# A change to a kernel

A Trainium2 kernel in Tile. Each change is traced through the code before it is run; then its result is given, and at the end why.

## The inputs

The reference program's inputs, by name, type and shape:

~~~text
L0_attn_hidden_states: float32 [8, 256, 256]
L0_attn_Wq: float32 [256, 256]
L0_attn_Wk: float32 [64, 256]
L0_attn_Wv: float32 [64, 256]
L0_attn_Wo: float32 [256, 256]
L0_ffn_gate_w: float32 [16, 256]
L0_ffn_expert_bias: float32 [16]
L0_ffn_w1: float32 [16, 256, 176]
L0_ffn_w2: float32 [16, 176, 256]
L0_ffn_w3: float32 [16, 256, 176]
L0_ffn_sw1: float32 [256, 352]
L0_ffn_sw2: float32 [352, 256]
L0_ffn_sw3: float32 [256, 352]
L0_c: float32 [8, 256]
L0_wmod: float32 [256, 1536]
~~~

## The kernel

This version passes the check below. Parts that the changes do not touch are left out, as marked.

~~~python
import math
from contextlib import ExitStack
import concourse.bass as bass
import concourse.tile as tile
from concourse import mybir
from concourse.masks import make_identity
from concourse._compat import with_exitstack
F32 = mybir.dt.float32
BF16 = mybir.dt.bfloat16
I32 = mybir.dt.int32
U32 = mybir.dt.uint32
AF = mybir.ActivationFunctionType
ALU = mybir.AluOpType
AX = mybir.AxisListType
PSUM = bass.MemoryType.PSUM
P = 128
B, S, HID = 8, 256, 256
NT = S // P
NK = HID // P
H, KV, D = 8, 2, 32
REP = H // KV
NH = H + 2 * KV
SW = 64
SCALAR = 256.0
QK_EPS = 1e-6
LN_EPS = 1e-5
SOFTCAP = 30.0
SIG_MIN = -87.0
E, INTER, NSH = 16, 176, 2
TOPK, G, TOPK_G = 4, 4, 2
EG = E // G
NE = E + NSH
NTOK = B * S
CAP = NTOK
MAXT = TOPK * NTOK // P + E - 1
W13 = 2 * INTER
HALF = INTER // 2
Q0 = P + SW
LIVE = P + Q0
HIDDEN = -16.0
ROW = HID + 2 * E
EARLY = 4
SH = NSH * INTER
SHC = [(c, min(P, SH - c)) for c in range(0, SH, P)]
WITHIN = "counts of tokens bound it: see MAXT and CAP"
ENG = mybir.EngineType
NOWHERE = float(1 << 20)
GROUPS = ((0, 1), (2, 3), (4, 5), (6,), (7,))
ORDERED = {ENG.PE, ENG.DVE, ENG.Activation}
BEHIND = mybir.DependencyInfo(mybir.DependencyClass.NoSync, mybir.DependencyReason.DATA)
# ... lines 51 to 69 left out
):
    nc = tc.nc
    const = ctx.enter_context(tc.tile_pool(name="const", bufs=1))
    keep = ctx.enter_context(tc.tile_pool(name="keep", bufs=B))
    mctx = ctx.enter_context(ExitStack())
    mp = mctx.enter_context(tc.tile_pool(name="modw", bufs=1, side="right"))
    c_sb = const.tile([B, HID], F32)
    nc.sync.dma_start(out=c_sb, in_=c_in)
    wmod_sb = mp.tile([P, NK, 6 * HID], F32)
    wmod_v = wmod.rearrange("(k p) n -> p k n", p=P)
    def load_mod(n):
        nc.sync.dma_start(
            out=wmod_sb[:, :, n * 512 : (n + 1) * 512], in_=wmod_v[:, :, n * 512 : (n + 1) * 512]
        )
    load_mod(0)
    xs = []
    for b in range(B):
        xs.append(keep.tile([P, NT, HID], F32, tag="x", name=f"x_{b}"))
    def load_x(b):
        nc.sync.dma_start(out=xs[b], in_=x_in[b].rearrange("(t p) d -> p t d", p=P))
    load_x(0)
    wqkv_sb = const.tile([P, NK, NH * D], F32)
    nc.sync.dma_start(out=wqkv_sb, in_=wqkvT.rearrange("(k p) n -> p k n", p=P))
    rope_sb = const.tile([P, NT, 2, D], F32)
    nc.sync.dma_start(out=rope_sb, in_=rope.rearrange("(t p) a d -> p t a d", p=P))
    load_x(1)
    for n in (1, 2):
        load_mod(n)
    wo_sb = const.tile([P, NK, HID], F32)
    nc.sync.dma_start(out=wo_sb, in_=woT.rearrange("(k p) n -> p k n", p=P))
    gw_sb = const.tile([P, NK, E], F32)
    nc.sync.dma_start(out=gw_sb, in_=gate_wT.rearrange("(k p) n -> p k n", p=P))
    bias_sb = const.tile([P, E], F32)
    nc.sync.dma_start(
        out=bias_sb,
        in_=expert_bias.rearrange("(o e) -> o e", o=1).to_broadcast([P, E]),
    )
    for b in range(2, B):
        load_x(b)
    ident = const.tile([P, P], F32)
    make_identity(nc, ident)
    nhalf = const.tile([P, NT * NH], F32)
    nc.gpsimd.memset(nhalf, -0.5)
    identb = const.tile([P, P], BF16)
    nc.gpsimd.tensor_copy(identb, ident)
    maskb = const.tile([P, LIVE], BF16)
    nc.gpsimd.memset(maskb, 0.0)
    for lo, n in ((0, P), (P, Q0)):
        nc.gpsimd.affine_select(
            out=maskb[:, lo : lo + n], in_=maskb[:, lo : lo + n], compare_op=ALU.is_ge, fill=HIDDEN,
            base=0, pattern=[[1, n]], channel_multiplier=-1,
        )
        nc.gpsimd.affine_select(
            out=maskb[:, lo : lo + n], in_=maskb[:, lo : lo + n], compare_op=ALU.is_ge, fill=HIDDEN,
            base=SW - 1, pattern=[[-1, n]], channel_multiplier=1,
        )
    pmask = const.tile([P, P], F32)
    nc.gpsimd.memset(pmask, -1.0)
    nc.scalar.activation(pmask, pmask, AF.Exp, scale=SOFTCAP)
    NPROB = 3
    probs = [const.tile([P, 2, P + S], F32, name=f"probs_{i}") for i in range(NPROB)]
    for pr in probs:
        nc.gpsimd.tensor_copy(
            pr[:, :, LIVE : P + S], pmask[:, 0 : S - Q0].unsqueeze(1).to_broadcast([P, 2, S - Q0])
        )
    lowG = const.tile([P, G, G], F32)
    nc.gpsimd.memset(lowG, 1.0)
    nc.gpsimd.affine_select(
        out=lowG, in_=lowG, compare_op=ALU.is_gt, fill=0.0,
        base=0, pattern=[[1, G], [-1, G]], channel_multiplier=0,
    )
    before = const.tile([P, P], F32)
    nc.gpsimd.memset(before, 1.0)
    nc.gpsimd.affine_select(
        out=before, in_=before, compare_op=ALU.is_gt, fill=0.0,
        base=0, pattern=[[1, P]], channel_multiplier=-1,
    )
    ones = const.tile([P, P], F32)
    nc.gpsimd.memset(ones, 1.0)
    mps_ctx = ctx.enter_context(ExitStack())
    mps = mps_ctx.enter_context(tc.tile_pool(name="modps", bufs=2, space=PSUM))
    st = const.tile([P, B, NT, 6], F32)
    mv = const.tile([P, B, NT, 2], F32)
    rs = const.tile([P, B, NT], F32)
    nmr = const.tile([P, B, NT], F32)
    def stats(b0, b1):
        for b in range(b0, b1):
            for t in range(NT):
                nc.vector.bn_stats(st[:, b, t, :], xs[b][:, t, :])
                nc.vector.bn_aggr(mv[:, b, t, :], st[:, b, t, :])
        nc.vector.tensor_scalar(rs[:, b0:b1], mv[:, b0:b1, :, 1], LN_EPS, None, ALU.add)
        n = (b1 - b0) * NT
        nc.gpsimd.tensor_tensor(
            rs[:, b0:b1], rs[:, b0:b1], nhalf[:, 0:n].rearrange("p (b t) -> p b t", t=NT), ALU.pow
        )
        nc.vector.scalar_tensor_tensor(
            nmr[:, b0:b1], mv[:, b0:b1, :, 0], -1.0, rs[:, b0:b1], ALU.mult, ALU.mult
        )
    gates = mp.tile([B, 2, HID], F32)
    modT = const.tile([P, 4, NK, B], F32)
    mod_sb = mp.tile([B, 6, HID], F32)
    pt = mps.tile([P, NK, B], F32, tag="pt", name="cT_ps")
    for k in range(NK):
        nc.tensor.transpose(pt[:, k, :], c_sb[:, k * P : (k + 1) * P], ident[:B, :B])
    cT = mp.tile([P, NK, B], F32)
    nc.vector.tensor_copy(cT, pt)
    sig = mp.tile([P, NK, B], F32)
    nc.vector.tensor_scalar(sig, cT, SIG_MIN, None, ALU.max)
    nc.scalar.activation(sig, sig, AF.Exp, scale=-1.0)
    nc.vector.tensor_scalar(sig, sig, 1.0, None, ALU.add)
    nc.vector.reciprocal(sig, sig)
    scT = mp.tile([P, NK, B], F32)
    nc.vector.tensor_tensor(scT, cT, sig, ALU.mult)
    stats(0, 1)
    mod_flat = mod_sb.rearrange("p a d -> p (a d)")
    def modulation(n):
        pm = mps.tile([B, 512], F32, tag="pm", name=f"mod_ps_{n}")
        for k in range(NK):
            nc.tensor.matmul(
                out=pm,
                lhsT=scT[:, k, :],
                rhs=wmod_sb[:, k, n * 512 : (n + 1) * 512],
                start=(k == 0),
                stop=(k == NK - 1),
            )
        nc.scalar.copy(mod_flat[:, n * 512 : (n + 1) * 512], pm)
    def columns(i, a):
        nc.vector.tensor_scalar(mod_sb[:, a + 1, :], mod_sb[:, a + 1, :], 1.0, None, ALU.add)
        pt2 = mps.tile([P, 2, NK, B], F32, tag="pt", name=f"modT_ps_{i}")
        for j in range(2):
            for k in range(NK):
                nc.tensor.transpose(
                    pt2[:, j, k, :], mod_sb[:, a + j, k * P : (k + 1) * P], ident[:B, :B]
                )
        nc.vector.tensor_copy(modT[:, i : i + 2], pt2)
    modulation(0)
    columns(0, 0)
    wv = wqkv_sb[:, :, (H + KV) * D :].rearrange("p k (h d) -> p k h d", d=D)
    wvm = mp.tile([P, NK, KV], F32)
    nc.vector.tensor_reduce(wvm, wv, AX.X, ALU.add)
    nc.vector.scalar_tensor_tensor(
        wv, wvm.unsqueeze(3).to_broadcast([P, NK, KV, D]), -1.0 / D, wv, ALU.mult, ALU.add
    )
    stats(1, 2)
    modulation(1)
    modulation(2)
    columns(2, 3)
    for i, a in enumerate((2, 5)):
        g = mod_sb[:, a, :]
        sgn = mp.tile([B, HID], F32, tag="sgn", name=f"sgn_{i}")
        nc.vector.tensor_scalar(sgn, g, 0.0, 2.0, ALU.is_ge, ALU.mult)
        mag = mp.tile([B, HID], F32, tag="mag", name=f"mag_{i}")
        nc.vector.scalar_tensor_tensor(mag, g, -1.0, g, ALU.mult, ALU.max)
        nc.vector.tensor_scalar(mag, mag, 0.25, None, ALU.max)
        nc.vector.scalar_tensor_tensor(gates[:, i, :], sgn, -1.0, mag, ALU.add, ALU.mult)
    gates_d = tc.dram_tile([2, B, HID], F32, name="gates_d")
    nc.sync.dma_start(out=gates_d.rearrange("a b d -> b a d"), in_=gates)
    def apart(ins, group):
        i = ins.ins if hasattr(ins, "ins") else ins
        if group in written:
            tc.declare_no_dep(i, group=group, reason="rows of their own")
        written.add(group)
        tc.add_to_no_dep_group(group, i)
    written = set()
    NB = NTOK // P
    acc = const.tile([P, E], F32)
    nc.vector.memset(acc, 0.0)
    first = const.tile([P, E], F32)
    nc.gpsimd.iota(
        first, pattern=[[CAP, E]], base=1, channel_multiplier=0,
        allow_small_or_imprecise_dtypes=True,
    )
    home = const.tile([P, NB], F32)
    for g in GROUPS:
        nc.gpsimd.iota(
            home[:, g[0] * NT : (g[-1] + 1) * NT], pattern=[[P - TOPK * NTOK, len(g) * NT]],
            base=g[0] * S - NTOK, channel_multiplier=1, allow_small_or_imprecise_dtypes=True,
        )
    tno = const.tile([E, MAXT], F32)
# ... lines 249 to 252 left out
    eno = const.tile([P, E], F32)
# ... lines 254 to 257 left out
    start = const.tile([E, 1], F32)
# ... lines 259 to 262 left out
    upto = const.tile([E, E], F32)
    nc.gpsimd.memset(upto, 1.0)
    nc.gpsimd.affine_select(
        out=upto, in_=upto, compare_op=ALU.is_ge, fill=0.0,
        base=0, pattern=[[1, E]], channel_multiplier=-1,
    )
    rows_d = tc.dram_tile([E * CAP + P, ROW], F32, name="rows_d")
    none = const.tile([P, ROW], F32)
    nc.gpsimd.memset(none[:, 0 : HID + E], 0.0)
    nc.gpsimd.memset(none[:, HID + E : ROW], NOWHERE)
    yt = tc.dram_tile([(TOPK * NTOK + MAXT * P), HID], F32, name="yt")
    apart_to = const.tile([P, MAXT], F32)
    nc.gpsimd.iota(
        apart_to, pattern=[[P, MAXT]], base=TOPK * NTOK, channel_multiplier=1,
        allow_small_or_imprecise_dtypes=True,
    )
    pno = const.tile([P, 1], F32)
    nc.gpsimd.iota(
        pno, pattern=[[0, 1]], base=0, channel_multiplier=1, allow_small_or_imprecise_dtypes=True,
    )
    mctx.close()
    mps_ctx.close()
    w13 = const.tile([P, NK, E, W13], F32)
    w2_sb = const.tile([HALF, 2, E, HID], F32)
    sw13_sb = const.tile([P, NK, 2, SH], F32)
    sw2_sb = const.tile([P, len(SHC), HID], F32)
    h2T = const.tile([P, NK, B, S], F32)
    def clear_rows():
        nc.sync.dma_start(
            out=rows_d[0 : E * CAP, :].rearrange("(e p) w -> p e w", e=E)[0:P],
            in_=none.unsqueeze(1).to_broadcast([P, E, ROW]),
        )
        nc.sync.dma_start(out=rows_d[E * CAP :, :], in_=none)
    def load_experts():
        for half, w in enumerate((sw1, sw3)):
            nc.sync.dma_start(
                out=sw13_sb[:, :, half, :], in_=w.rearrange("(k p) h -> p k h", p=P)
            )
        for i, (c, n) in enumerate(SHC):
            nc.sync.dma_start(out=sw2_sb[:n, i, :], in_=sw2[c : c + n, :])
        for e0 in range(0, E, EG):
            for half, w in enumerate((w1, w3)):
                for k in range(NK):
                    nc.sync.dma_start(
                        out=w13[:, k, e0 : e0 + EG, half * INTER : (half + 1) * INTER],
                        in_=w[e0 : e0 + EG, k * P : (k + 1) * P, :].rearrange("e p h -> p e h"),
                    )
        for i in range(2):
            nc.sync.dma_start(
                out=w2_sb[:, i], in_=w2[:, i * HALF : (i + 1) * HALF, :].rearrange("e p d -> p e d")
            )
    with ExitStack() as actx:
        actx.enter_context(tc.manual_schedule(engines=ORDERED))
        wk = actx.enter_context(tc.tile_pool(name="wk", bufs=2))
        ps_m = actx.enter_context(tc.tile_pool(name="ps_m", bufs=2, space=PSUM))
        ps_s = actx.enter_context(tc.tile_pool(name="ps_s", bufs=2, space=PSUM))
        ps_o = actx.enter_context(tc.tile_pool(name="ps_o", bufs=2, space=PSUM))
        def misc(name):
            return ps_m.tile([P, 512], F32, tag="mm", name=name)
        def transposed(src, name):
            pt = misc(f"pt_{name}").rearrange("p (k s) -> p k s", k=NK)
            for k in range(NK):
                for t in range(NT):
                    nc.tensor.transpose(
                        pt[:, k, t * P : (t + 1) * P], src[:, t, k * P : (k + 1) * P], ident
                    )
            return pt
        def modulate(dst, pt, i, b):
            for k in range(NK):
                nc.scalar.activation(
                    dst[:, k], pt[:, k], AF.Identity,
                    bias=modT[:, i, k, b : b + 1], scale=modT[:, i + 1, k, b : b + 1],
                )
        x1n, hTs, rs_q, qkvs, units, turned, pvs, ats, aTs, pws, x2n, pts, lgs, gas, hids, sqs, pays = (
            {} for _ in range(17)
        )
        puts = []
        powers = []
        def power(out, in_):
            powers.append(nc.gpsimd.tensor_tensor(out, in_, nhalf[:, 0 : in_.shape[-1]], ALU.pow))
        def put_some(n):
            for _ in range(min(n, len(puts))):
                put = puts.pop(0)()
                tc.add_manual_dep(
                    getattr(put, "ins", put), getattr(powers[-1], "ins", powers[-1]).name, BEHIND,
                    reason="powers first",
                )
        def norm_stage(b):
            xn = wk.tile([P, NT, HID], F32, tag="xn", name=f"xn_{b}")
            for t in range(NT):
                nc.scalar.activation(
                    xn[:, t, :], xs[b][:, t, :], AF.Identity,
                    bias=nmr[:, b, t : t + 1], scale=rs[:, b, t : t + 1],
                )
            x1n[b] = xn
        def turn_norm_stage(b):
            pt = transposed(x1n.pop(b), f"a{b}")
            hT = wk.tile([P, NK, S], F32, tag="hT", name=f"hT_{b}", bufs=1)
            modulate(hT, pt, 0, b)
            hTs[b] = hT
            ga = wk.tile([P, HID], F32, tag="ga", name=f"ga_{b}", bufs=3)
            nc.sync.dma_start(out=ga, in_=gates_d[0, b : b + 1, :].to_broadcast([P, HID]))
            gas[b] = ga
        def qkv_stage(b, t):
            hd = D // 2
            if t == 0:
                r = wk.tile([P, NT, H + KV, D], F32, tag="r", name=f"r_{b}", bufs=3)
                v = wk.tile([P, NT, KV, D], F32, tag="v", name=f"v_{b}", bufs=3)
                rs_q[b] = (r, v)
            r, v = rs_q[b]
            hT = hTs[b]
            pq = misc(f"pq_{b}_{t}")
            for k in range(NK):
                nc.tensor.matmul(
                    out=pq[:, 0 : NH * D],
                    lhsT=hT[:, k, t * P : (t + 1) * P],
                    rhs=wqkv_sb[:, k, :],
                    start=(k == 0),
                    stop=(k == NK - 1),
                )
            pqh = pq[:, 0 : NH * D].rearrange("p (h d) -> p h d", d=D)
            qk = pqh[:, 0 : H + KV, :]
            shape = [P, H + KV, D]
            nc.vector.tensor_tensor(
                r[:, t], qk, rope_sb[:, t, 0, :].unsqueeze(1).to_broadcast(shape), ALU.mult
            )
            rot = wk.tile([P, H + KV, D], F32, tag="rot", name=f"rot_{b}_{t}", bufs=1)
            for lo, hi in ((0, hd), (hd, 0)):
                nc.vector.tensor_tensor(
                    rot[:, :, lo : lo + hd], qk[:, :, hi : hi + hd],
                    rope_sb[:, t, 1, lo : lo + hd].unsqueeze(1).to_broadcast([P, H + KV, hd]),
                    ALU.mult,
                )
            nc.scalar.copy(v[:, t], pqh[:, H + KV : NH, :])
            nc.vector.tensor_tensor(r[:, t], r[:, t], rot, ALU.add)
        def centre_stage(b):
            r, v = rs_q[b]
            n = NT * (H + KV)
            rf = r.rearrange("p t h d -> p (t h) d")
            mean = wk.tile([P, n], F32, tag="mean", name=f"mean_{b}")
            nc.vector.tensor_reduce(mean, rf, AX.X, ALU.add)
            nc.vector.scalar_tensor_tensor(
                rf, mean.unsqueeze(2).to_broadcast([P, n, D]), -1.0 / D, rf, ALU.mult, ALU.add
            )
            m = NT * NH
            sq = wk.tile([P, m, D], F32, tag="sq", name=f"sq_{b}", bufs=1)
            nc.scalar.activation(sq[:, n:m, :], v.rearrange("p t h d -> p (t h) d"), AF.Square)
            nc.scalar.activation(sq[:, 0:n, :], rf, AF.Square)
            sqs[b] = sq
        def unit_stage(b):
            r, v = rs_q[b]
            sq = sqs.pop(b)
            rstd = wk.tile([P, NT * NH], F32, tag="rstd", name=f"rstd_{b}", bufs=3)
            nc.vector.tensor_reduce(rstd, sq, AX.X, ALU.add)
            nc.vector.tensor_scalar(rstd, rstd, D * QK_EPS, None, ALU.add)
            power(rstd, rstd)
            qkvs[b] = (r, v, rstd)
        def heads_stage(b):
            r, v, rstd = qkvs.pop(b)
            n = NT * (H + KV)
            rq = rstd[:, 0:n].rearrange("p (t h) -> p t h", t=NT)
            qn = wk.tile([P, NT, H, D], F32, tag="qn", name=f"qn_{b}", bufs=1)
            nc.vector.tensor_tensor(
                qn, r[:, :, 0:H, :],
                rq[:, :, 0:H].unsqueeze(3).to_broadcast([P, NT, H, D]), ALU.mult,
            )
            kn = wk.tile([P, NT, KV, REP, D], F32, tag="kn", name=f"kn_{b}", bufs=1)
            for t in range(NT):
                shape = [P, KV, REP, D]
                nc.vector.tensor_tensor(
                    kn[:, t], r[:, t, H : H + KV, :].unsqueeze(2).to_broadcast(shape),
                    rq[:, t, H : H + KV].unsqueeze(2).unsqueeze(3).to_broadcast(shape), ALU.mult,
                )
            va = wk.tile([P, NT, KV, D + 1], F32, tag="va", name=f"va_{b}", bufs=3)
            nc.gpsimd.memset(va[:, :, :, D : D + 1], 1.0)
            nc.vector.scalar_tensor_tensor(
                va[:, :, :, 0:D], v, math.sqrt(D),
                rstd[:, n:].rearrange("p (t h) -> p t h", t=NT).unsqueeze(3)
                .to_broadcast([P, NT, KV, D]), ALU.mult, ALU.mult,
            )
            units[b] = (qn, kn, va)
        def turn_stage(b):
            qn, kn, va = units.pop(b)
            qT = wk.tile([P, NK, S], F32, tag="qT", name=f"qT_{b}")
            kT = wk.tile([P, KV, S], F32, tag="kT", name=f"kT_{b}")
            pt = transposed(qn.rearrange("p t h d -> p t (h d)"), f"q{b}")
            nc.scalar.copy(qT, pt)
            pt = transposed(kn.rearrange("p t g r d -> p t (g r d)"), f"k{b}")
            nc.scalar.copy(kT, pt)
            turned[b] = (qT, kT, va)
        def scores(b, pr):
            qT, kT, va = turned[b]
            c = 2 * pr // REP
            ps = ps_s.tile([P, 2, 512], F32, tag="sc", name=f"sc_{b}_{pr}")
            for j in range(2):
                nc.tensor.matmul(
                    out=ps[:, j, 0:LIVE], lhsT=identb, rhs=maskb, start=True, stop=False,
                    skip_group_check=True,
                )
            for blk in range(2):
                for j in range(2):
                    r0 = ((2 * pr + j) % REP) * D
                    rows = slice(r0, r0 + D)
                    lo, n, q0 = ((P, Q0, 0), (0, P, P))[blk]
                    nc.tensor.matmul(
                        out=ps[:, j, lo : lo + n], lhsT=kT[rows, c, blk * P : (blk + 1) * P],
                        rhs=qT[rows, c, q0 : q0 + n], start=False, stop=True,
                        skip_group_check=True,
                    )
            th = probs[(4 * b + pr) % NPROB][:, :, 0:LIVE]
            nc.scalar.activation(
                th, ps[:, :, 0:LIVE], AF.Tanh, scale=SCALAR / math.sqrt(D) / SOFTCAP * D
            )
            nc.scalar.activation(th, th, AF.Exp, scale=SOFTCAP)
        def values(b, pr):
# ... lines 478 to 480 left out
            if pr % 2 == 0:
                pv = ps_o.tile([P, NT, REP, D + 1], F32, tag="pv", name=f"pv_{b}_{c}")
# ... lines 483 to 496 left out
        def average(b, c):
            pv = pvs.pop((b, c))
            if c == 0:
                ats[b] = wk.tile([P, NT, HID], F32, tag="at", name=f"at_{b}", bufs=1)
            at = ats[b][:, :, c * P : (c + 1) * P].rearrange("p t (h d) -> p t h d", d=D)
            rec = wk.tile([P, NT, REP], F32, tag="rec", name=f"rec_{b}_{c}")
            nc.vector.reciprocal(rec, pv[:, :, :, D])
            nc.vector.tensor_tensor(
                at, pv[:, :, :, 0:D], rec.unsqueeze(3).to_broadcast([P, NT, REP, D]), ALU.mult
            )
        def turn_average_stage(b):
            pts[b] = transposed(ats.pop(b), f"o{b}")
        def project_stage(b):
            aT = wk.tile([P, NK, S], F32, tag="aT", name=f"aT_{b}", bufs=1)
            nc.scalar.copy(aT, pts.pop(b))
            aTs[b] = aT
        def project_stage2(b):
            aT = aTs.pop(b)
            pw = misc(f"pw_{b}").rearrange("p (t d) -> p t d", t=NT)
            for t in range(NT):
                for k in range(NK):
                    nc.tensor.matmul(
                        out=pw[:, t, :], lhsT=aT[:, k, t * P : (t + 1) * P], rhs=wo_sb[:, k, :],
                        start=(k == 0), stop=(k == NK - 1),
                    )
            pws[b] = pw
        def residual_stage(b):
            ao = wk.tile([P, NT, HID], F32, tag="ao", name=f"ao_{b}", bufs=1)
            nc.vector.tensor_tensor(
                ao, pws.pop(b), gas.pop(b).unsqueeze(1).to_broadcast([P, NT, HID]), ALU.mult
            )
            nc.vector.tensor_tensor(xs[b], xs[b], ao, ALU.add)
            for t in range(NT):
                nc.vector.bn_stats(st[:, b, t, :], xs[b][:, t, :])
                nc.vector.bn_aggr(mv[:, b, t, :], st[:, b, t, :])
            nc.vector.tensor_scalar(rs[:, b], mv[:, b, :, 1], LN_EPS, None, ALU.add)
            power(rs[:, b], rs[:, b])
        def norm2_stage(b):
            xn = wk.tile([P, NT, HID], F32, tag="xn2", name=f"xn2_{b}", bufs=1)
            for t in range(NT):
                nc.vector.tensor_scalar(
                    xn[:, t, :], xs[b][:, t, :], mv[:, b, t, 0:1], rs[:, b, t : t + 1],
                    ALU.subtract, ALU.mult,
                )
            x2n[b] = xn
        def turn_norm2_stage(b):
            pts[b] = transposed(x2n.pop(b), f"f{b}")
        def modulate2_stage(b):
            modulate(h2T[:, :, b, :], pts.pop(b), 2, b)
        def gate_stage(b):
            pr = misc(f"pr_{b}")[:, 0 : NT * E].rearrange("p (t e) -> p t e", t=NT)
            for t in range(NT):
                for k in range(NK):
                    nc.tensor.matmul(
                        out=pr[:, t, :], lhsT=h2T[:, k, b, t * P : (t + 1) * P], rhs=gw_sb[:, k, :],
                        start=(k == 0), stop=(k == NK - 1),
                    )
            i = next(i for i, g in enumerate(GROUPS) if b in g)
            if b == GROUPS[i][0]:
                lgs[i] = wk.tile([P, 2 * NT, E], F32, tag="sg", name=f"sg_{i}", bufs=4)
            t0 = (b - GROUPS[i][0]) * NT
            nc.vector.tensor_scalar(lgs[i][:, t0 : t0 + NT], pr, SIG_MIN, None, ALU.max)
        def back_stage(b):
            i = next(i for i, g in enumerate(GROUPS) if b in g)
            if b == GROUPS[i][0]:
                pays[i] = wk.tile([P, 2 * NT, ROW], F32, tag="pay", name=f"pay_{i}", bufs=3)
            t0 = (b - GROUPS[i][0]) * NT
            pb = misc(f"pb_{b}").rearrange("p (t d) -> p t d", t=NT)
            for t in range(NT):
                for k in range(NK):
                    nc.tensor.transpose(
                        pb[:, t, k * P : (k + 1) * P], h2T[:, k, b, t * P : (t + 1) * P], ident
                    )
            nc.scalar.copy(pays[i][:, t0 : t0 + NT, 0:HID], pb)
        def shared_up(b0, i):
            c, n = SHC[i]
            if i == 0:
                hids[b0] = wk.tile([P, len(SHC), NT, S], F32, tag="hsh", name=f"hsh_{b0}", bufs=1)
            hsh = hids[b0]
            pus = ps_s.tile([P, 2, NT, S], F32, tag="sc", name=f"us_{b0}_{i}")
# ... lines 577 to 583 left out
            si = wk.tile([P, NT, S], F32, tag="qT", name=f"sis_{b0}_{i}")
            nc.scalar.activation(si[:n], pus[:n, 0], AF.Silu)
            nc.vector.tensor_tensor(hsh[:n, i], si[:n], pus[:n, 1], ALU.mult)
        def shared_down(b):
# ... lines 588 to 596 left out
            z = wk.tile([P, NT, HID], F32, tag="ao", name=f"z_{b}", bufs=1)
            gb = wk.tile([P, HID], F32, tag="gb", name=f"gb_{b}", bufs=1)
# ... lines 599 to 603 left out
        NX = 8 - TOPK
        GONE, NIL, DONE = -1e30, -2e30, -3e30
        masked = [const.tile([P, 2 * NT, E + NX], F32, name=f"masked_{i}") for i in range(2)]
        for m in masked:
            nc.vector.memset(m[:, :, E:], NIL)
        def route_stage(i):
            n = len(GROUPS[i]) * NT
            n0 = GROUPS[i][0] * NT
            def small(shape, tag):
                return wk.tile(
                    [P, 2 * NT, *shape], F32, tag=tag, name=f"{tag}_{i}", bufs=1
                )[:, 0:n]
# ... lines 616 to 686 left out
            idx = wk.tile([P, 2 * NT, TOPK], U32, tag="idx", name=f"idx_{i}", bufs=5)[:, 0:n]
            nc.vector.tensor_scalar(idx, rtop[:, :, 0:TOPK], -1.0, None, ALU.add)
            pay = pays.pop(i)[:, 0:n]
            def put(t, k):
                def issue():
                    ins = nc.gpsimd.indirect_dma_start(
                        out=rows_d[:, :],
                        out_offset=bass.IndirectOffsetOnAxis(ap=idx[:, t, k : k + 1], axis=0),
                        in_=pay[:, t, :], in_offset=None,
                    )
                    apart(ins, "put")
                    return ins
                return issue
# ... lines 700 to 716 left out
        routes = []
        def route_some(n):
            for _ in range(n):
                if routes and next(routes[0], routes) is routes:
                    routes.pop(0)
        todo = [(shared_up, b0, i) for b0 in range(0, EARLY, NT) for i in range(len(SHC))]
        for b0 in range(EARLY - NT, -1, -NT):
            at_ = (b0 // NT + 1) * len(SHC)
            todo[at_:at_] = [(shared_down, b0), (shared_down, b0 + 1)]
        def shared_some(n):
            for _ in range(min(n, len(todo))):
                f, *args = todo.pop(0)
                f(*args)
        def when(f, b, *args):
            if 0 <= b < B:
                f(b, *args)
        for b in range(2):
            norm_stage(b)
            turn_norm_stage(b)
            for t in range(NT):
                qkv_stage(b, t)
            centre_stage(b)
            if b == 0:
                unit_stage(b)
                heads_stage(b)
                turn_stage(b)
        stats(2, B)
        norm_stage(2)
        for b in range(B + 2):
            when(scores, b, 0)
            when(unit_stage, b + 1)
            when(values, b - 1, 3)
            when(average, b - 1, 1)
            route_some(1)
            when(norm2_stage, b - 2)
            when(scores, b, 1)
            when(turn_norm_stage, b + 2)
            route_some(1)
            when(scores, b, 2)
            when(turn_average_stage, b - 1)
            when(values, b, 0)
            when(project_stage, b - 1)
            when(heads_stage, b + 1)
            when(qkv_stage, b + 2, 0)
            when(qkv_stage, b + 2, 1)
            when(scores, b, 3)
            when(project_stage2, b - 1)
            when(turn_norm2_stage, b - 2)
            when(norm_stage, b + 3)
            when(modulate2_stage, b - 2)
            put_some(1)
            when(values, b, 2)
            put_some(7)
            when(residual_stage, b - 1)
            when(turn_stage, b + 1)
            when(centre_stage, b + 2)
            route_some(1)
            when(values, b, 1)
            when(average, b, 0)
            when(back_stage, b - 2)
            when(gate_stage, b - 2)
            if b == 0:
                clear_rows()
                load_experts()
            for i, g in enumerate(GROUPS):
                if g[-1] == b - 2:
                    routes.append(route_stage(i))
            if b >= B - 1:
                route_some(2)
            if b == B:
                shared_some(10)
        route_some(99)
        put_some(len(puts))
        shared_some(99)
    tp = ctx.enter_context(tc.tile_pool(name="tp", bufs=1))
    tctx = ctx.enter_context(ExitStack())
    hp = tctx.enter_context(tc.tile_pool(name="hp", bufs=3))
    ps_u = ctx.enter_context(tc.tile_pool(name="ps_u", bufs=4, space=PSUM))
    ps_t = ctx.enter_context(tc.tile_pool(name="ps_t", bufs=2, space=PSUM))
    ps_y = ctx.enter_context(tc.tile_pool(name="ps_y", bufs=2, space=PSUM))
    pc = ps_t.tile([E, 8], F32, tag="t", name="pc")
    nc.tensor.matmul(out=pc[:, 0:1], lhsT=acc, rhs=ones[:, 0:1], start=True, stop=True)
    nti = tp.tile([E, 1], I32)
    nc.vector.tensor_scalar(nti, pc[:, 0:1], float(P - 1), None, ALU.add)
    nc.vector.tensor_scalar(nti, nti, P.bit_length() - 1, None, ALU.arith_shift_right)
    ntf = tp.tile([E, 1], F32)
    nc.vector.tensor_copy(ntf, nti)
    lastr = tp.tile([E, 1], F32)
    nc.vector.tensor_scalar(lastr, pc[:, 0:1], -float(P), 0.0, ALU.add, ALU.max)
    pc2 = ps_t.tile([E, 8], F32, tag="t", name="pc2")
    nc.tensor.matmul(out=pc2[:, 0:1], lhsT=upto, rhs=ntf, start=True, stop=True)
    cum = tp.tile([E, 1], F32)
    nc.vector.tensor_copy(cum, pc2[:, 0:1])
    prev = tp.tile([E, 1], F32)
    nc.vector.tensor_tensor(prev, cum, ntf, ALU.subtract)
    past = tp.tile([E, MAXT], F32)
    nc.vector.tensor_scalar(past, tno, cum, None, ALU.is_ge)
    mine = tp.tile([E, MAXT], F32)
    nc.vector.scalar_tensor_tensor(mine, tno, prev, past, ALU.is_ge, ALU.subtract)
    at_row = tp.tile([E, MAXT], F32)
    nc.vector.tensor_scalar(at_row, tno, prev, float(P), ALU.subtract, ALU.mult)
    again = tp.tile([E, MAXT], F32)
# ... lines 819 to 822 left out
    pj = ps_t.tile([P, 3, MAXT], F32, tag="t", name="pj")
# ... lines 824 to 826 left out
    tab = tp.tile([1, 2, MAXT], I32)
    nc.vector.tensor_scalar(tab[:, 1, :], pj[0:1, 1, :], float(E * CAP), None, ALU.add)
    whose = tp.tile([P, MAXT], F32)
    nc.vector.tensor_scalar(whose, pj[:, 0, :], float(E - 1), None, ALU.min)
    nc.vector.tensor_copy(tab[:, 0, :], whose[0:1, :])
    its = tp.tile([P, MAXT, E], F32)
# ... lines 833 to 836 left out
    done = tp.tile([P, MAXT], F32)
    nc.vector.tensor_scalar(done, pj[:, 2, :], pno, NOWHERE, ALU.is_gt, ALU.mult)
    xts, hts, sels = {}, {}, {}
    def fetch(j):
        r = nc.values_load(
            tab[0:1, 1, j : j + 1], engines=(ENG.SP,), min_val=0, max_val=E * CAP,
            skip_runtime_bounds_check_because=WITHIN,
        )
        x = hp.tile([P, ROW], F32, tag="xr", name=f"xr_{j}", bufs=6)
        nc.sync.dma_start(out=x, in_=rows_d[bass.ds(r, P), :])
        xts[j] = x
    def turn(j):
        x = xts[j]
        pt = ps_t.tile([P, NK, P], F32, tag="t", name=f"xt_{j}")
        for k in range(NK):
            nc.tensor.transpose(pt[:, k, :], x[:, k * P : (k + 1) * P], ident)
        xT = hp.tile([P, NK, P], F32, tag="xT", name=f"xT_{j}")
        nc.scalar.copy(xT, pt)
        xts[j] = xT
        both = hp.tile([P, 2, E], F32, tag="both", name=f"both_{j}")
# ... lines 857 to 860 left out
        sel = hp.tile([P, 2], F32, tag="sel", name=f"sel_{j}", bufs=6)
        nc.vector.tensor_reduce(sel, both, AX.X, ALU.add)
        to = hp.tile([P, 1], U32, tag="to", name=f"to_{j}", bufs=8)
# ... lines 864 to 867 left out
    def up(j):
# ... lines 869 to 873 left out
        pu = ps_u.tile([P, W13], F32, tag="u", name=f"u_{j}")
# ... lines 875 to 880 left out
        h = hp.tile([P, INTER], F32, tag="h", name=f"h_{j}")
# ... lines 882 to 884 left out
    def flip(j):
        h, e = hts[j]
        ph = ps_t.tile([HALF, 2, P], F32, tag="t", name=f"ph_{j}")
        for i in range(2):
            nc.tensor.transpose(ph[:, i, :], h[:, i * HALF : (i + 1) * HALF], ident)
        hT = hp.tile([HALF, 2, P], F32, tag="hT", name=f"hT_{j}")
        nc.scalar.copy(hT, ph)
        hts[j] = (hT, e)
    def down(j):
        h, e = hts.pop(j)
        py = ps_y.tile([P, HID], F32, tag="y", name=f"py_{j}")
        for i in range(2):
            nc.tensor.matmul(
                out=py, lhsT=h[:, i, :],
                rhs=w2_sb[:, i, bass.ds(e, 1), :].rearrange("p o d -> p (o d)"),
                start=(i == 0), stop=(i == 1),
            )
        sel, to = sels.pop(j)
        y = hp.tile([P, HID], F32, tag="yr", name=f"yr_{j}", bufs=4)
        nc.vector.tensor_scalar(y, py, sel[:, 0:1], None, ALU.mult)
        apart(
            nc.gpsimd.indirect_dma_start(
                out=yt[:, :], out_offset=bass.IndirectOffsetOnAxis(ap=to[:, 0:1], axis=0),
                in_=y, in_offset=None,
# ... lines 909 to 912 left out
    for i in range(MAXT + stages[-1][1]):
        for stage, late in stages:
            if 0 <= i - late < MAXT:
                stage(i - late)
    tctx.close()
    ep = ctx.enter_context(tc.tile_pool(name="ep", bufs=3))
    gots = {}
    def collect(b):
        got = ep.tile([P, NT, TOPK, HID], F32, tag="got", name=f"got_{b}")
        for k in range(TOPK):
            nc.sync.dma_start(
                out=got[:, :, k, :],
                in_=yt[k * NTOK + b * S : k * NTOK + (b + 1) * S, :].rearrange(
                    "(t p) d -> p t d", p=P
                ),
            )
        gb = ep.tile([P, HID], F32, tag="gb", name=f"gb_{b}")
        nc.sync.dma_start(out=gb, in_=gates_d[1, b : b + 1, :].to_broadcast([P, HID]))
        gots[b] = (got, gb)
    def combine(b, py=None):
        got, gb = gots.pop(b)
        o = ep.tile([P, NT, HID], F32, tag="o", name=f"o_{b}")
        nc.vector.tensor_tensor(o, got[:, :, 0, :], got[:, :, 1, :], ALU.add)
        o2 = ep.tile([P, NT, HID], F32, tag="o2", name=f"o2_{b}")
# ... lines 937 to 949 left out
    for b0 in range(EARLY, B, NT):
        hsh = ep.tile([P, len(SHC), NT, S], F32, tag="hsh", name=f"hsh_{b0}", bufs=2)
        for i, (c, n) in enumerate(SHC):
            pus = [ps_u.tile([P, NT, S], F32, tag="u", name=f"us_{b0}_{i}_{a}") for a in range(2)]
# ... lines 954 to 960 left out
            si = ep.tile([P, NT, S], F32, tag="sis", name=f"sis_{b0}_{i}", bufs=2)
            nc.scalar.activation(si[:n], pus[0][:n], AF.Silu)
            nc.vector.tensor_tensor(hsh[:n, i], si[:n], pus[1][:n], ALU.mult)
        for bb in range(NT):
            b = b0 + bb
            py = ps_y.tile([P, NT, HID], F32, tag="y", name=f"pz_{b}")
# ... lines 967 to 974 left out
def _rope_tables(np):
    inv = np.float32(1.0) / np.power(
        np.float32(1000000.0), np.arange(0, D, 2, dtype=np.float32) / np.float32(D)
    ).astype(np.float32)
    freqs = np.arange(S, dtype=np.float32)[:, None] * inv[None, :]
    cos, sin = np.cos(freqs), np.sin(freqs)
    return np.stack(
        [np.concatenate([cos, cos], -1), np.concatenate([-sin, sin], -1)], axis=1
    ).astype(np.float32)
def kernel(**inputs):
# ... lines 985 to 1011 left out
    for name, v in feeds:
        v = _np.ascontiguousarray(v)
        arrays[f"in_{name}_dram"] = v
        args.append(
            nc.dram_tensor(
# ... lines 1017 to 1019 left out
    args.append(nc.dram_tensor("out_0_dram", (B, S, HID), F32, kind="ExternalOutput").ap())
# ... lines 1021 to 1025 left out
~~~

## The check

Each version is built for the chip and then run in the instruction-level simulator with its race detector on. The run must end, and the outputs must be finite and agree with the reference within bounds. A version can fail by a data race, a semaphore race, a deadlock, NaN or inf, wrong values, a read of memory that it has not written, or a refusal by the build. The simulator fills memory that was never written with NaN and refuses most reads of bytes that still belong to an earlier tile. Tile gives a tile its slot at its first write; tiles of one tag take their slots in the order in which the code first writes them, while other ready work may be reordered; a deadlock over slots is found when the kernel is built. The race detector takes semaphore waits and drains, with what follows from them, as order. Queue order serves between TensorE's matmuls and transposes, except in the row-tile case below; on another engine it does not order a compute instruction's write after an earlier compute instruction's read, whatever the distance. It also counts as data races, when nothing orders them, two engines on one PSUM bank and 32-partition quadrant, reads included; two matmuls from different row tiles of one tiling mode into one bank and quadrant; and two Pool instructions in which different Q7 cores both read or both write the same 16 partitions, the cores being counted from each operand's start partition. A wait on an engine's compute instruction covers its earlier compute instructions. Most reads of SBUF or PSUM bytes last written under another tensor's name are refused, padding included.

## Change 1, to the kernel above

~~~diff
--- before.py
+++ after.py
@@ -93,8 +93,8 @@
     rope_sb = const.tile([P, NT, 2, D], F32)
     nc.sync.dma_start(out=rope_sb, in_=rope.rearrange("(t p) a d -> p t a d", p=P))
     load_x(1)
-    for n in (1, 2):
-        load_mod(n)
+    load_x(2)
+    load_mod(1)
     wo_sb = const.tile([P, NK, HID], F32)
     nc.sync.dma_start(out=wo_sb, in_=woT.rearrange("(k p) n -> p k n", p=P))
     gw_sb = const.tile([P, NK, E], F32)
@@ -104,7 +104,9 @@
         out=bias_sb,
         in_=expert_bias.rearrange("(o e) -> o e", o=1).to_broadcast([P, E]),
     )
-    for b in range(2, B):
+    load_x(3)
+    load_mod(2)
+    for b in range(4, B):
         load_x(b)
     ident = const.tile([P, P], F32)
     make_identity(nc, ident)
@@ -146,84 +148,13 @@
     )
     ones = const.tile([P, P], F32)
     nc.gpsimd.memset(ones, 1.0)
-    mps_ctx = ctx.enter_context(ExitStack())
-    mps = mps_ctx.enter_context(tc.tile_pool(name="modps", bufs=2, space=PSUM))
     st = const.tile([P, B, NT, 6], F32)
     mv = const.tile([P, B, NT, 2], F32)
     rs = const.tile([P, B, NT], F32)
     nmr = const.tile([P, B, NT], F32)
-    def stats(b0, b1):
-        for b in range(b0, b1):
-            for t in range(NT):
-                nc.vector.bn_stats(st[:, b, t, :], xs[b][:, t, :])
-                nc.vector.bn_aggr(mv[:, b, t, :], st[:, b, t, :])
-        nc.vector.tensor_scalar(rs[:, b0:b1], mv[:, b0:b1, :, 1], LN_EPS, None, ALU.add)
-        n = (b1 - b0) * NT
-        nc.gpsimd.tensor_tensor(
-            rs[:, b0:b1], rs[:, b0:b1], nhalf[:, 0:n].rearrange("p (b t) -> p b t", t=NT), ALU.pow
-        )
-        nc.vector.scalar_tensor_tensor(
-            nmr[:, b0:b1], mv[:, b0:b1, :, 0], -1.0, rs[:, b0:b1], ALU.mult, ALU.mult
-        )
-    gates = mp.tile([B, 2, HID], F32)
     modT = const.tile([P, 4, NK, B], F32)
-    mod_sb = mp.tile([B, 6, HID], F32)
-    pt = mps.tile([P, NK, B], F32, tag="pt", name="cT_ps")
-    for k in range(NK):
-        nc.tensor.transpose(pt[:, k, :], c_sb[:, k * P : (k + 1) * P], ident[:B, :B])
-    cT = mp.tile([P, NK, B], F32)
-    nc.vector.tensor_copy(cT, pt)
-    sig = mp.tile([P, NK, B], F32)
-    nc.vector.tensor_scalar(sig, cT, SIG_MIN, None, ALU.max)
-    nc.scalar.activation(sig, sig, AF.Exp, scale=-1.0)
-    nc.vector.tensor_scalar(sig, sig, 1.0, None, ALU.add)
-    nc.vector.reciprocal(sig, sig)
     scT = mp.tile([P, NK, B], F32)
-    nc.vector.tensor_tensor(scT, cT, sig, ALU.mult)
-    stats(0, 1)
-    mod_flat = mod_sb.rearrange("p a d -> p (a d)")
-    def modulation(n):
-        pm = mps.tile([B, 512], F32, tag="pm", name=f"mod_ps_{n}")
-        for k in range(NK):
-            nc.tensor.matmul(
-                out=pm,
-                lhsT=scT[:, k, :],
-                rhs=wmod_sb[:, k, n * 512 : (n + 1) * 512],
-                start=(k == 0),
-                stop=(k == NK - 1),
-            )
-        nc.scalar.copy(mod_flat[:, n * 512 : (n + 1) * 512], pm)
-    def columns(i, a):
-        nc.vector.tensor_scalar(mod_sb[:, a + 1, :], mod_sb[:, a + 1, :], 1.0, None, ALU.add)
-        pt2 = mps.tile([P, 2, NK, B], F32, tag="pt", name=f"modT_ps_{i}")
-        for j in range(2):
-            for k in range(NK):
-                nc.tensor.transpose(
-                    pt2[:, j, k, :], mod_sb[:, a + j, k * P : (k + 1) * P], ident[:B, :B]
-                )
-        nc.vector.tensor_copy(modT[:, i : i + 2], pt2)
-    modulation(0)
-    columns(0, 0)
-    wv = wqkv_sb[:, :, (H + KV) * D :].rearrange("p k (h d) -> p k h d", d=D)
-    wvm = mp.tile([P, NK, KV], F32)
-    nc.vector.tensor_reduce(wvm, wv, AX.X, ALU.add)
-    nc.vector.scalar_tensor_tensor(
-        wv, wvm.unsqueeze(3).to_broadcast([P, NK, KV, D]), -1.0 / D, wv, ALU.mult, ALU.add
-    )
-    stats(1, 2)
-    modulation(1)
-    modulation(2)
-    columns(2, 3)
-    for i, a in enumerate((2, 5)):
-        g = mod_sb[:, a, :]
-        sgn = mp.tile([B, HID], F32, tag="sgn", name=f"sgn_{i}")
-        nc.vector.tensor_scalar(sgn, g, 0.0, 2.0, ALU.is_ge, ALU.mult)
-        mag = mp.tile([B, HID], F32, tag="mag", name=f"mag_{i}")
-        nc.vector.scalar_tensor_tensor(mag, g, -1.0, g, ALU.mult, ALU.max)
-        nc.vector.tensor_scalar(mag, mag, 0.25, None, ALU.max)
-        nc.vector.scalar_tensor_tensor(gates[:, i, :], sgn, -1.0, mag, ALU.add, ALU.mult)
     gates_d = tc.dram_tile([2, B, HID], F32, name="gates_d")
-    nc.sync.dma_start(out=gates_d.rearrange("a b d -> b a d"), in_=gates)
     def apart(ins, group):
         i = ins.ins if hasattr(ins, "ins") else ins
         if group in written:
@@ -280,20 +211,20 @@
     nc.gpsimd.iota(
         pno, pattern=[[0, 1]], base=0, channel_multiplier=1, allow_small_or_imprecise_dtypes=True,
     )
-    mctx.close()
-    mps_ctx.close()
-    w13 = const.tile([P, NK, E, W13], F32)
-    w2_sb = const.tile([HALF, 2, E, HID], F32)
-    sw13_sb = const.tile([P, NK, 2, SH], F32)
-    sw2_sb = const.tile([P, len(SHC), HID], F32)
-    h2T = const.tile([P, NK, B, S], F32)
     def clear_rows():
         nc.sync.dma_start(
             out=rows_d[0 : E * CAP, :].rearrange("(e p) w -> p e w", e=E)[0:P],
             in_=none.unsqueeze(1).to_broadcast([P, E, ROW]),
         )
         nc.sync.dma_start(out=rows_d[E * CAP :, :], in_=none)
+    h2T = const.tile([P, NK, B, S], F32)
     def load_experts():
+        mctx.close()
+        wp = ctx.enter_context(tc.tile_pool(name="wp", bufs=1, side="right"))
+        w13 = wp.tile([P, NK, E, W13], F32)
+        w2_sb = wp.tile([HALF, 2, E, HID], F32)
+        sw13_sb = wp.tile([P, NK, 2, SH], F32)
+        sw2_sb = wp.tile([P, len(SHC), HID], F32)
         for half, w in enumerate((sw1, sw3)):
             nc.sync.dma_start(
                 out=sw13_sb[:, :, half, :], in_=w.rearrange("(k p) h -> p k h", p=P)
@@ -311,6 +242,7 @@
             nc.sync.dma_start(
                 out=w2_sb[:, i], in_=w2[:, i * HALF : (i + 1) * HALF, :].rearrange("e p d -> p e d")
             )
+        return w13, w2_sb, sw13_sb, sw2_sb
     with ExitStack() as actx:
         actx.enter_context(tc.manual_schedule(engines=ORDERED))
         wk = actx.enter_context(tc.tile_pool(name="wk", bufs=2))
@@ -347,6 +279,66 @@
                     getattr(put, "ins", put), getattr(powers[-1], "ins", powers[-1]).name, BEHIND,
                     reason="powers first",
                 )
+        def condition_stage(_):
+            pt = misc("cT_ps")[:, 0 : NK * B].rearrange("p (k b) -> p k b", k=NK)
+            for k in range(NK):
+                nc.tensor.transpose(pt[:, k, :], c_sb[:, k * P : (k + 1) * P], ident[:B, :B])
+            cT = wk.tile([P, NK, B], F32, tag="rec", name="cT")
+            nc.vector.tensor_copy(cT, pt)
+            sig = wk.tile([P, NK, B], F32, tag="rec", name="sig")
+            nc.vector.tensor_scalar(sig, cT, SIG_MIN, None, ALU.max)
+            nc.scalar.activation(sig, sig, AF.Exp, scale=-1.0)
+            nc.vector.tensor_scalar(sig, sig, 1.0, None, ALU.add)
+            nc.vector.reciprocal(sig, sig)
+            nc.vector.tensor_tensor(scT, cT, sig, ALU.mult)
+        def columns_stage(i):
+            pt = misc(f"modT_ps_{i}")[:, 0 : 2 * NK * B].rearrange("p (j k b) -> p j k b", j=2, k=NK)
+            for j in range(2):
+                for kb in range(NK):
+                    c0 = (3 * i + j) * HID + kb * P
+                    for k in range(NK):
+                        nc.tensor.matmul(
+                            out=pt[:, j, kb, :], lhsT=wmod_sb[:, k, c0 : c0 + P], rhs=scT[:, k, :],
+                            start=(k == 0), stop=(k == NK - 1),
+                        )
+            nc.vector.tensor_copy(modT[:, 2 * i], pt[:, 0])
+            nc.vector.tensor_scalar(modT[:, 2 * i + 1], pt[:, 1], 1.0, None, ALU.add)
+        def rows_stage(_):
+            pm = misc("gates_ps")[:B].rearrange("p (i d) -> p i d", i=2)
+            for i in range(2):
+                c0 = (3 * i + 2) * HID
+                for k in range(NK):
+                    nc.tensor.matmul(
+                        out=pm[:, i, :], lhsT=scT[:, k, :], rhs=wmod_sb[:, k, c0 : c0 + HID],
+                        start=(k == 0), stop=(k == NK - 1),
+                    )
+            g = mp.tile([B, 2, HID], F32)
+            nc.scalar.copy(g, pm)
+            sgn = mp.tile([B, 2, HID], F32)
+            nc.vector.tensor_scalar(sgn, g, 0.0, 2.0, ALU.is_ge, ALU.mult)
+            mag = mp.tile([B, 2, HID], F32)
+            nc.vector.scalar_tensor_tensor(mag, g, -1.0, g, ALU.mult, ALU.max)
+            nc.vector.tensor_scalar(mag, mag, 0.25, None, ALU.max)
+            nc.vector.scalar_tensor_tensor(g, sgn, -1.0, mag, ALU.add, ALU.mult)
+            nc.sync.dma_start(out=gates_d.rearrange("a b d -> b a d"), in_=g)
+        def fold_stage(_):
+            wv = wqkv_sb[:, :, (H + KV) * D :].rearrange("p k (h d) -> p k h d", d=D)
+            wvm = wk.tile([P, NK, KV], F32, tag="rec", name="wvm")
+            nc.vector.tensor_reduce(wvm, wv, AX.X, ALU.add)
+            nc.vector.scalar_tensor_tensor(
+                wv, wvm.unsqueeze(3).to_broadcast([P, NK, KV, D]), -1.0 / D, wv, ALU.mult, ALU.add
+            )
+        def moments(b):
+            for t in range(NT):
+                nc.vector.bn_stats(st[:, b, t, :], xs[b][:, t, :])
+                nc.vector.bn_aggr(mv[:, b, t, :], st[:, b, t, :])
+            nc.vector.tensor_scalar(rs[:, b], mv[:, b, :, 1], LN_EPS, None, ALU.add)
+            power(rs[:, b], rs[:, b])
+        def stats_stage(b):
+            moments(b)
+            nc.vector.scalar_tensor_tensor(
+                nmr[:, b], mv[:, b, :, 0], -1.0, rs[:, b], ALU.mult, ALU.mult
+            )
         def norm_stage(b):
             xn = wk.tile([P, NT, HID], F32, tag="xn", name=f"xn_{b}")
             for t in range(NT):
@@ -360,9 +352,6 @@
             hT = wk.tile([P, NK, S], F32, tag="hT", name=f"hT_{b}", bufs=1)
             modulate(hT, pt, 0, b)
             hTs[b] = hT
-            ga = wk.tile([P, HID], F32, tag="ga", name=f"ga_{b}", bufs=3)
-            nc.sync.dma_start(out=ga, in_=gates_d[0, b : b + 1, :].to_broadcast([P, HID]))
-            gas[b] = ga
         def qkv_stage(b, t):
             hd = D // 2
             if t == 0:
@@ -451,6 +440,10 @@
             nc.scalar.copy(kT, pt)
             turned[b] = (qT, kT, va)
         def scores(b, pr):
+            if pr == 0:
+                ga = wk.tile([P, HID], F32, tag="ga", name=f"ga_{b}", bufs=2)
+                nc.sync.dma_start(out=ga, in_=gates_d[0, b : b + 1, :].to_broadcast([P, HID]))
+                gas[b] = ga
             qT, kT, va = turned[b]
             c = 2 * pr // REP
             ps = ps_s.tile([P, 2, 512], F32, tag="sc", name=f"sc_{b}_{pr}")
@@ -526,11 +519,7 @@
                 ao, pws.pop(b), gas.pop(b).unsqueeze(1).to_broadcast([P, NT, HID]), ALU.mult
             )
             nc.vector.tensor_tensor(xs[b], xs[b], ao, ALU.add)
-            for t in range(NT):
-                nc.vector.bn_stats(st[:, b, t, :], xs[b][:, t, :])
-                nc.vector.bn_aggr(mv[:, b, t, :], st[:, b, t, :])
-            nc.vector.tensor_scalar(rs[:, b], mv[:, b, :, 1], LN_EPS, None, ALU.add)
-            power(rs[:, b], rs[:, b])
+            moments(b)
         def norm2_stage(b):
             xn = wk.tile([P, NT, HID], F32, tag="xn2", name=f"xn2_{b}", bufs=1)
             for t in range(NT):
@@ -730,59 +719,67 @@
         def when(f, b, *args):
             if 0 <= b < B:
                 f(b, *args)
-        for b in range(2):
-            norm_stage(b)
-            turn_norm_stage(b)
-            for t in range(NT):
-                qkv_stage(b, t)
-            centre_stage(b)
-            if b == 0:
-                unit_stage(b)
-                heads_stage(b)
-                turn_stage(b)
-        stats(2, B)
-        norm_stage(2)
+        when(condition_stage, 0)
+        when(stats_stage, 0)
+        when(columns_stage, 0)
+        when(norm_stage, 0)
+        when(turn_norm_stage, 0)
+        when(fold_stage, 0)
+        when(qkv_stage, 0, 0)
+        when(qkv_stage, 0, 1)
+        when(stats_stage, 1)
+        when(norm_stage, 1)
+        when(turn_norm_stage, 1)
+        when(centre_stage, 0)
+        when(rows_stage, 0)
+        when(unit_stage, 0)
+        when(qkv_stage, 1, 0)
+        when(qkv_stage, 1, 1)
+        when(stats_stage, 2)
+        when(norm_stage, 2)
+        when(heads_stage, 0)
+        when(turn_stage, 0)
+        when(centre_stage, 1)
+        when(columns_stage, 1)
+        clear_rows()
+        w13, w2_sb, sw13_sb, sw2_sb = load_experts()
         for b in range(B + 2):
             when(scores, b, 0)
             when(unit_stage, b + 1)
-            when(values, b - 1, 3)
+            put_some(6)
+            when(norm2_stage, b - 2)
+            when(turn_norm_stage, b + 2)
             when(average, b - 1, 1)
+            when(turn_norm2_stage, b - 2)
+            when(turn_average_stage, b - 1)
+            when(scores, b, 1)
+            when(project_stage, b - 1)
+            when(modulate2_stage, b - 2)
             route_some(1)
-            when(norm2_stage, b - 2)
-            when(scores, b, 1)
-            when(turn_norm_stage, b + 2)
+            when(values, b, 0)
+            when(qkv_stage, b + 2, 0)
+            when(gate_stage, b - 2)
+            when(back_stage, b - 2)
             route_some(1)
             when(scores, b, 2)
-            when(turn_average_stage, b - 1)
-            when(values, b, 0)
-            when(project_stage, b - 1)
+            when(values, b, 1)
+            when(project_stage2, b - 1)
             when(heads_stage, b + 1)
-            when(qkv_stage, b + 2, 0)
+            when(average, b, 0)
             when(qkv_stage, b + 2, 1)
             when(scores, b, 3)
-            when(project_stage2, b - 1)
-            when(turn_norm2_stage, b - 2)
+            when(residual_stage, b - 1)
+            put_some(2)
+            when(values, b, 2)
+            when(turn_stage, b + 1)
+            when(values, b, 3)
+            when(centre_stage, b + 2)
+            when(stats_stage, b + 3)
             when(norm_stage, b + 3)
-            when(modulate2_stage, b - 2)
-            put_some(1)
-            when(values, b, 2)
-            put_some(7)
-            when(residual_stage, b - 1)
-            when(turn_stage, b + 1)
-            when(centre_stage, b + 2)
-            route_some(1)
-            when(values, b, 1)
-            when(average, b, 0)
-            when(back_stage, b - 2)
-            when(gate_stage, b - 2)
-            if b == 0:
-                clear_rows()
-                load_experts()
             for i, g in enumerate(GROUPS):
                 if g[-1] == b - 2:
                     routes.append(route_stage(i))
-            if b >= B - 1:
-                route_some(2)
+            route_some(1 if b < B - 1 else 3)
             if b == B:
                 shared_some(10)
         route_some(99)
@@ -905,7 +902,7 @@
         apart(
             nc.gpsimd.indirect_dma_start(
                 out=yt[:, :], out_offset=bass.IndirectOffsetOnAxis(ap=to[:, 0:1], axis=0),
-                in_=y, in_offset=None,
+                in_=y, in_offset=None, compute_op=ALU.add,
             ),
             "done",
         )
~~~

### Trace

1. The diff, hunk by hunk.
 - Loads: `load_mod(1)`, `load_mod(2)`, `load_x(2)` and `load_x(3)` change order on the SP queue. Buffers are the same.
 - Setup: the `modps` PSUM pool, `stats`, `modulation`, `columns`, the weight fold and the gate arithmetic leave the prologue. `scT`, `modT` and `gates_d` stay.
 - `load_experts` now closes `mctx`, opens `wp` (right side), allocates the four weight tiles and returns them. `h2T` stays in `const`.
 - New stages: `condition_stage`, `columns_stage`, `rows_stage`, `fold_stage`, `moments`, `stats_stage`. They touch tags `mm` and `rec`, and pool `mp`.
 - `ga` moves from `turn_norm_stage` to `scores`, with `bufs` 3 to 2.
 - `residual_stage` calls `moments`.
 - The prologue and main loop are reordered.
 - `down`: the scatter into `yt` gains `compute_op=ALU.add`.

2. Loads. `columns_stage(0)` reads `wmod` columns 0..511, which `load_mod(0)` covers. `columns_stage(1)` reads 768..1279, which loads 1 and 2 cover. `rows_stage` reads 512..767 and 1280..1535, also covered. Each read is of a tile whose writer is traced before it, so Tile supplies the wait.

3. Are the new modulation values the same? `out[m,b]` is the sum over rows of `wmod_sb[:, k, c0 : c0 + P]` times `scT[:, k, :]`. For i=0 the blocks are 0 and 1, for i=1 blocks 3 and 4, matching the old `columns(0, 0)` and `columns(2, 3)`. The `+1.0` falls on j=1 as before. Gates use blocks 2 and 5, with the same sign and magnitude steps. Values agree. Several accumulation groups share one bank, but each finishes its two k steps before the next starts, so a later `start` clears only bits that no open group needs.

4. New operands. DVE and ACT read PSUM in fp32 and write SBUF. No Pool instruction touches PSUM: `power` works on `rs` and `nhalf`, both SBUF. `c_sb`, `ident` and `wmod_sb` are all written earlier. Legal.

5. Tag `rec`, 2 slots: `cT`, `sig`, `wvm`. `wvm` takes `cT`'s slot, last read by `tensor_tensor(scT, cT, sig, ALU.mult)`, earlier on DVE. The first `rec_0_0` takes `sig`'s slot, and `sig` ends at that same instruction.

6. PSUM space: `mm` 2 banks, `sc` 2×2, `pv` 2, so 8. The removed pool was closed before these opened, so nothing grows. In SBUF the weights are 45056 + 32768 + 5632 + 3072 = 86528 bytes, formerly in `const`, now in `wp` where `mp` stood. `mp` (12288 for `wmod_sb` plus a few KiB) is gone before `wp` opens. The closing waits for the last `mp` users, `columns_stage(1)` and the gates DMA, both traced before `load_experts()`. Closures such as `shared_up` see the enclosing names assigned by `w13, w2_sb, sw13_sb, sw2_sb = load_experts()`.

7. `mm` in a middle trip: a, f, o, pq0, gate, pb, pw, pq1, q, k share two slots. o waits for `modulate` of a, before it on ACT. pq0 waits for `project_stage`, and gate for `modulate2_stage`; both precede. pb waits for pq0's DVE and ACT readers, traced before. pw waits for the gate's DVE read, pq1 for pb's copy, q for pq1's readers, k for `residual_stage`. All are traced earlier, so no cycle shows. Any `mm` use in the omitted part of `route_stage` is not visible.

8. `probs`: slot (4b+pr)%3. `scores(b,3)` reuses the slot of pr 0, after `values(b,0)`. `scores(b+1,0)` reuses that of pr 1, after `values(b,1)`. `pv_b_0` ends at `average(b,0)` before `pv_{b+1}_0`; `pv_b_1` ends at `average(b,1)` in trip b+1, before `values(b+1,2)`. `at_b` starts after `turn_average_stage(b-1)`. Closed.

9. Does `ga` with two slots stall? `ga_b` is filled at trip b and read by `residual_stage(b)` in trip b+1; `ga_{b+2}` comes in trip b+2. Two suffice. The DMA reads `gates_d` after its traced write.

10. `hT` (one slot): hT_0 is read by both `qkv_stage(0, t)` before `turn_norm_stage(1)`. `sq`, `qn`, `kn`, `xn2`, `aT` and `ao` likewise end before their next first write. `pts` keys b-1 and b-2 differ.

11. Might `pay` (3 slots) wait on puts traced later? In trip 9 only 6 of the 8 puts precede `back_stage(7)`. A late put would still depend on an earlier power, its idx, its pay and the writes of `clear_rows`, none of which waits for that copy in the printed lines. No cycle follows; the number of yields in the route is not printed.

12. First and last trips: `powers` is filled by `stats_stage(0)`, so `powers[-1]` exists. `norm2_stage(b-2)` follows `residual_stage(b-2)` of the preceding trip. Trips 8 and 9 drop out-of-range stages through `when`.

13. `down`: `out=yt[:, :]` with `compute_op=ALU.add`. It issues from GpSimd, and the Trainium skill (DMA) ties accumulate to that queue, so the form is legal. It also states that an accumulating DMA reads its destination and writes it later. Who writes `yt` before? The printed code makes it with `yt = tc.dram_tile([(TOPK * NTOK + MAXT * P), HID], F32, name="yt")`. `clear_rows` clears only `rows_d`. The only printed writer is this scatter, and the diff adds no clear. Under plain copy none was needed: each real row was simply overwritten.

14. First trip, j=0: row r of `yt` holds the simulator's NaN fill, and NaN + y is NaN. The same holds for a middle tile and the last, because each real row has a destination of its own, which is what `apart(..., "done")` declares. `collect` then reads `yt[k*NTOK + b*S : ...]` into `got`, and `combine` adds `got[:, :, 0, :]` to `got[:, :, 1, :]`: the NaN lies in rows that `collect` reads for every batch.

15. Could the accumulates race instead? Rows are distinct for real tokens and `apart_to` supplies separate spare rows; the exact lines forming `to` are left out. Nothing printed makes two scatters meet on one row.

16. Weighing. The reordered stages and the moved pool close on printed lines. The added accumulate onto `yt`, which no printed line initialises, is met on every schedule. A refusal of the unwritten read is the near alternative, but the stated treatment of unwritten memory is a NaN fill, so NaN is expected first, in `yt` and then in the output.

Verdict before the run: it produces NaN or inf (chance of passing: 5 in 100).

### Result

The version produced NaN or inf.

~~~text
NonfiniteError: yt_168 has 65536 nan elements, 100%
~~~

## Trying a fix

Steps 13 and 14 found it: `compute_op=ALU.add` in `down` adds `y` to the NaN fill of `yt`. The message's 65536 elements equal one `collect` read, S × HID = 256 × 256, and 100% means every row carried the fill.

~~~diff
--- before.py
+++ after.py
@@ -903,5 +903,5 @@
             nc.gpsimd.indirect_dma_start(
                 out=yt[:, :], out_offset=bass.IndirectOffsetOnAxis(ap=to[:, 0:1], axis=0),
-                in_=y, in_offset=None, compute_op=ALU.add,
+                in_=y, in_offset=None,
             ),
             "done",
~~~

A plain scatter overwrites each real row once, so `collect` reads finite data with no clear of `yt`, and `combine` still adds the TOPK rows. No space or instruction is added. The reordered stages, the pool `wp` and the two `ga` slots stay. The build and the run reached `yt` with them, so a hidden fault would most likely be wrong values in the routing, whose lines are partly left out. Chance of passing: 91 in 100.

The patched version passed the check.

The run confirms that removing `compute_op=ALU.add` cures the NaN. In the simulator it also passes the moved stages, the pool `wp` and the two `ga` slots together, though no run tested any of them alone; the patched version was not run on a chip. The patch gives up only the accumulate, and adds no order. The other place to mend would be a clear of the destination rows before `down`.

## Why change 1 failed

The rule that decides is the read-modify-write of an accumulating DMA, from the DMA page of the Trainium skill, combined with the check's NaN fill of unwritten memory. Before the change the plain `in_=y, in_offset=None` protected these lines: it overwrites a row without reading it, so no clear was needed. A chip would be harmed too: the sum would start from whatever those HBM bytes held. On a chip this was not run.

The trace in hindsight. The forecast of the trace was right, and steps 13 and 14 decided it. The bytes of step 6 recount to 86528, and the banks to 8.

The pass of the patched version settles the slot, space and order doubts of steps 5 to 11 in the simulator, and shows no second fault behind the first.

Step 11 leaned on the unprinted route code, and step 15 on the left-out lines that form `to`. Step 16's expectation of NaN in the output was not shown by a run, since the message names `yt_168` and not the output.

To carry over. When a DMA gains an accumulate operand, look for an earlier write that initialises every destination element it adds to, because the accumulate reads what a plain copy only overwrote.
